# Three-slot image buffering for the patch convolution, with the third slot placed in a scratch region shared with setup constants

A Trainium2 kernel in raw Bass, reviewed for correctness before it was run.

## The reference

~~~python
import numpy as np
import jax
import jax.numpy as jnp
def _softmax(x, axis=-1):
    return jax.nn.softmax(x, axis=axis)
def _gelu(x):
    return jax.nn.gelu(x, approximate=True)
def _silu(x):
    return jax.nn.silu(x)
def _sigmoid(x):
    return jax.nn.sigmoid(x)
def _layernorm(x, axis=-1, eps=1e-05):
    m = jnp.mean(x, axis=axis, keepdims=True)
    v = jnp.var(x, axis=axis, keepdims=True)
    return (x - m) / jnp.sqrt(v + eps)
def _scatter_add(tgt, idx, src, axis=0):
    return tgt.at[idx].add(src)
def _segment_sum(src, seg, n):
    return jax.ops.segment_sum(src, seg, n)
kernel_name = 'mk_early_fusion_d1_tok_img512_r4_0fade8'
def setup_inputs(seed: int=0):
    np.random.seed(seed)
    _w = jnp.asarray
    def _rec_inputs():
        import jax
        import jax.numpy as jnp
        _rk = jax.random.key(seed)
        x = 7.57192e-06 + 1.00007 * jax.random.normal(jax.random.fold_in(_rk, 1), (64, 3, 224, 224), jnp.float32)
        txt = -1.28643e-11 + 0.999988 * jax.random.normal(jax.random.fold_in(_rk, 2), (64, 77, 128), jnp.float32)
        return (x, txt)
    x, txt = _rec_inputs()
    def _L0_tok_setup():
        import jax, jax.numpy as jnp
        import numpy as np
        DEPTH = 4
        HEADS = 8
        DIM = 128
        HID = 256
        P = 16
        IMG = 224
        GRID = IMG // P
        NPATCH = GRID * GRID
        NTOK = NPATCH + 1
        BATCH = 64
        EPS = 1e-05
        def layernorm(x, w, b):
            mu = jnp.mean(x, axis=-1, keepdims=True)
            var = jnp.mean(jnp.square(x - mu), axis=-1, keepdims=True)
            return (x - mu) * jax.lax.rsqrt(var + EPS) * w + b
        key = jax.random.key(seed)
        ks = jax.random.split(key, 12)
        s = 0.02
        inp = {'x': jax.random.normal(ks[0], (BATCH, 3, IMG, IMG), jnp.float32), 'conv_w': jax.random.normal(ks[1], (3 * P * P, DIM), jnp.float32) * s, 'conv_b': jnp.zeros((DIM,), jnp.float32), 'cls_token': jax.random.normal(ks[2], (1, 1, DIM), jnp.float32) * s, 'pos_embed': jax.random.normal(ks[3], (1, NTOK, DIM), jnp.float32) * s, 'ln1_w': jnp.ones((DEPTH, DIM), jnp.float32), 'ln1_b': jnp.zeros((DEPTH, DIM), jnp.float32), 'qkv_w': jax.random.normal(ks[4], (DEPTH, DIM, 3 * DIM), jnp.float32) * s, 'qkv_b': jnp.zeros((DEPTH, 3 * DIM), jnp.float32), 'proj_w': jax.random.normal(ks[5], (DEPTH, DIM, DIM), jnp.float32) * s, 'proj_b': jnp.zeros((DEPTH, DIM), jnp.float32), 'ln2_w': jnp.ones((DEPTH, DIM), jnp.float32), 'ln2_b': jnp.zeros((DEPTH, DIM), jnp.float32), 'fc1_w': jax.random.normal(ks[6], (DEPTH, DIM, HID), jnp.float32) * s, 'fc1_b': jnp.zeros((DEPTH, HID), jnp.float32), 'fc2_w': jax.random.normal(ks[7], (DEPTH, HID, DIM), jnp.float32) * s, 'fc2_b': jnp.zeros((DEPTH, DIM), jnp.float32), 'norm_w': jnp.ones((DIM,), jnp.float32), 'norm_b': jnp.zeros((DIM,), jnp.float32)}
        return inp
    _L0_tok_all = _L0_tok_setup()
    _L0_tok_in = {k: v for k, v in _L0_tok_all.items() if k in ('conv_w', 'conv_b', 'cls_token', 'pos_embed', 'ln1_w', 'ln1_b', 'qkv_w', 'qkv_b', 'proj_w', 'proj_b', 'ln2_w', 'ln2_b', 'fc1_w', 'fc1_b', 'fc2_w', 'fc2_b', 'norm_w', 'norm_b')}
    del _L0_tok_all
    def _L0_attn_setup():
        import jax, jax.numpy as jnp
        import numpy as np
        NUM_HEADS = 8
        key = jax.random.key(seed)
        k1, k2, k3 = jax.random.split(key, 3)
        B, N, C = (4, 512, 128)
        x = jax.random.normal(k1, (B, N, C), dtype=jnp.float32)
        q_w = jax.random.normal(k2, (C, C), dtype=jnp.float32) * 0.02
        kv_w = jax.random.normal(k3, (2 * C, C), dtype=jnp.float32) * 0.02
        return {'x': x, 'q_w': q_w, 'kv_w': kv_w}
    _L0_attn_all = _L0_attn_setup()
    _L0_attn_in = {k: v for k, v in _L0_attn_all.items() if k in ('q_w', 'kv_w')}
    del _L0_attn_all
    def _L0_ffn_setup():
        import jax, jax.numpy as jnp
        import numpy as np
        D = 128
        E = 8
        K = 2
        EXP = 4
        LN_EPS = 1e-05
        key = jax.random.key(seed)
        ks = jax.random.split(key, 8)
        B, T = (8, 512)
        Dh = D * EXP
        x = jax.random.normal(ks[0], (B, T, D), dtype=jnp.float32)
        ln_g = jnp.ones((D,), dtype=jnp.float32)
        ln_b = jnp.zeros((D,), dtype=jnp.float32)
        lim_r = np.sqrt(6.0 / (D + E)).astype(np.float32)
        w_r = jax.random.uniform(ks[1], (E, D), dtype=jnp.float32, minval=-lim_r, maxval=lim_r)
        b_r = jnp.zeros((E,), dtype=jnp.float32)
        lim1 = np.sqrt(6.0 / (D + Dh)).astype(np.float32)
        W1 = jax.random.uniform(ks[2], (E, D, Dh), dtype=jnp.float32, minval=-lim1, maxval=lim1)
        b1 = jnp.zeros((E, Dh), dtype=jnp.float32)
        W2 = jax.random.uniform(ks[3], (E, Dh, D), dtype=jnp.float32, minval=-lim1, maxval=lim1)
        b2 = jnp.zeros((E, D), dtype=jnp.float32)
        return {'x': x, 'ln_g': ln_g, 'ln_b': ln_b, 'w_r': w_r, 'b_r': b_r, 'W1': W1, 'b1': b1, 'W2': W2, 'b2': b2}
    _L0_ffn_all = _L0_ffn_setup()
    _L0_ffn_in = {k: v for k, v in _L0_ffn_all.items() if k in ('ln_g', 'ln_b', 'w_r', 'b_r', 'W1', 'b1', 'W2', 'b2')}
    del _L0_ffn_all
    return {'x': x, 'txt': txt, 'L0_tok_conv_w': _L0_tok_in['conv_w'], 'L0_tok_conv_b': _L0_tok_in['conv_b'], 'L0_tok_cls_token': _L0_tok_in['cls_token'], 'L0_tok_pos_embed': _L0_tok_in['pos_embed'], 'L0_tok_ln1_w': _L0_tok_in['ln1_w'], 'L0_tok_ln1_b': _L0_tok_in['ln1_b'], 'L0_tok_qkv_w': _L0_tok_in['qkv_w'], 'L0_tok_qkv_b': _L0_tok_in['qkv_b'], 'L0_tok_proj_w': _L0_tok_in['proj_w'], 'L0_tok_proj_b': _L0_tok_in['proj_b'], 'L0_tok_ln2_w': _L0_tok_in['ln2_w'], 'L0_tok_ln2_b': _L0_tok_in['ln2_b'], 'L0_tok_fc1_w': _L0_tok_in['fc1_w'], 'L0_tok_fc1_b': _L0_tok_in['fc1_b'], 'L0_tok_fc2_w': _L0_tok_in['fc2_w'], 'L0_tok_fc2_b': _L0_tok_in['fc2_b'], 'L0_tok_norm_w': _L0_tok_in['norm_w'], 'L0_tok_norm_b': _L0_tok_in['norm_b'], 'L0_attn_q_w': _L0_attn_in['q_w'], 'L0_attn_kv_w': _L0_attn_in['kv_w'], 'L0_ffn_ln_g': _L0_ffn_in['ln_g'], 'L0_ffn_ln_b': _L0_ffn_in['ln_b'], 'L0_ffn_w_r': _L0_ffn_in['w_r'], 'L0_ffn_b_r': _L0_ffn_in['b_r'], 'L0_ffn_W1': _L0_ffn_in['W1'], 'L0_ffn_b1': _L0_ffn_in['b1'], 'L0_ffn_W2': _L0_ffn_in['W2'], 'L0_ffn_b2': _L0_ffn_in['b2']}
def reference(x, txt, L0_tok_conv_w, L0_tok_conv_b, L0_tok_cls_token, L0_tok_pos_embed, L0_tok_ln1_w, L0_tok_ln1_b, L0_tok_qkv_w, L0_tok_qkv_b, L0_tok_proj_w, L0_tok_proj_b, L0_tok_ln2_w, L0_tok_ln2_b, L0_tok_fc1_w, L0_tok_fc1_b, L0_tok_fc2_w, L0_tok_fc2_b, L0_tok_norm_w, L0_tok_norm_b, L0_attn_q_w, L0_attn_kv_w, L0_ffn_ln_g, L0_ffn_ln_b, L0_ffn_w_r, L0_ffn_b_r, L0_ffn_W1, L0_ffn_b1, L0_ffn_W2, L0_ffn_b2):
    import jax
    import jax.numpy as jnp
    def _L0_tok_ref(x, conv_w, conv_b, cls_token, pos_embed, ln1_w, ln1_b, qkv_w, qkv_b, proj_w, proj_b, ln2_w, ln2_b, fc1_w, fc1_b, fc2_w, fc2_b, norm_w, norm_b):
        import jax, jax.numpy as jnp
        import numpy as np
        DEPTH = 4
        HEADS = 8
        DIM = 128
        HID = 256
        P = 16
        IMG = 224
        GRID = IMG // P
        NPATCH = GRID * GRID
        NTOK = NPATCH + 1
        BATCH = 64
        EPS = 1e-05
        def layernorm(x, w, b):
            mu = jnp.mean(x, axis=-1, keepdims=True)
            var = jnp.mean(jnp.square(x - mu), axis=-1, keepdims=True)
            return (x - mu) * jax.lax.rsqrt(var + EPS) * w + b
        B = x.shape[0]
        hd = DIM // HEADS
        scale = hd ** (-0.5)
        patches = x.reshape(B, 3, GRID, P, GRID, P)
        patches = patches.transpose(0, 2, 4, 1, 3, 5).reshape(B, NPATCH, 3 * P * P)
        tok = patches @ conv_w + conv_b
        cls = jnp.broadcast_to(cls_token, (B, 1, DIM))
        h = jnp.concatenate([cls, tok], axis=1) + pos_embed
        for i in range(DEPTH):
            y = layernorm(h, ln1_w[i], ln1_b[i])
            qkv = (y @ qkv_w[i] + qkv_b[i]).reshape(B, NTOK, 3, HEADS, hd)
            qkv = qkv.transpose(2, 0, 3, 1, 4)
            q, k, v = (qkv[0], qkv[1], qkv[2])
            attn = jax.nn.softmax(jnp.einsum('bhnd,bhmd->bhnm', q, k) * scale, axis=-1)
            o = jnp.einsum('bhnm,bhmd->bhnd', attn, v)
            o = o.transpose(0, 2, 1, 3).reshape(B, NTOK, DIM)
            h = h + (o @ proj_w[i] + proj_b[i])
            y = layernorm(h, ln2_w[i], ln2_b[i])
            y = jax.nn.gelu(y @ fc1_w[i] + fc1_b[i], approximate=False)
            h = h + (y @ fc2_w[i] + fc2_b[i])
        return layernorm(h, norm_w, norm_b)
    def _L0_attn_ref(x, q_w, kv_w):
        import jax, jax.numpy as jnp
        import numpy as np
        NUM_HEADS = 8
        B, N, C = x.shape
        H = NUM_HEADS
        D = C // H
        halfB = B // 2
        q = (x @ q_w.T).reshape(B, N, H, D)
        kv = (x @ kv_w.T).reshape(B, N, 2, H, D)
        k, v = (kv[:, :, 0], kv[:, :, 1])
        k = jnp.concatenate([k[halfB:], k[:halfB]], axis=0)
        v = jnp.concatenate([v[halfB:], v[:halfB]], axis=0)
        scores = jnp.einsum('bnhd,bmhd->bhnm', q, k) / jnp.sqrt(jnp.float32(C))
        prob = jax.nn.softmax(scores, axis=-1)
        out = jnp.einsum('bhnm,bmhd->bndh', prob, v).reshape(B, N, C)
        return out
    def _L0_ffn_ref(x, ln_g, ln_b, w_r, b_r, W1, b1, W2, b2):
        import jax, jax.numpy as jnp
        import numpy as np
        D = 128
        E = 8
        K = 2
        EXP = 4
        LN_EPS = 1e-05
        B, T, d = x.shape
        mu = jnp.mean(x, axis=-1, keepdims=True)
        var = jnp.mean(jnp.square(x - mu), axis=-1, keepdims=True)
        h = (x - mu) * jax.lax.rsqrt(var + LN_EPS) * ln_g + ln_b
        logits = jnp.einsum('btd,ed->bte', h, w_r) + b_r
        topk_vals, topk_idx = jax.lax.top_k(logits, K)
        gates = jax.nn.softmax(topk_vals, axis=-1)
        hf = h.reshape(B * T, d)
        hid = jax.nn.gelu(jnp.einsum('nd,edf->nef', hf, W1) + b1, approximate=False)
        expert_stack = jnp.einsum('nef,efd->ned', hid, W2) + b2
        idx_flat = topk_idx.reshape(B * T, K)
        gates_flat = gates.reshape(B * T, K)
        gathered = jnp.take_along_axis(expert_stack, idx_flat[:, :, None], axis=1)
        mixed = jnp.sum(gathered * gates_flat[:, :, None], axis=1).reshape(B, T, d)
        return x + mixed
    h = _L0_tok_ref(x, L0_tok_conv_w, L0_tok_conv_b, L0_tok_cls_token, L0_tok_pos_embed, L0_tok_ln1_w, L0_tok_ln1_b, L0_tok_qkv_w, L0_tok_qkv_b, L0_tok_proj_w, L0_tok_proj_b, L0_tok_ln2_w, L0_tok_ln2_b, L0_tok_fc1_w, L0_tok_fc1_b, L0_tok_fc2_w, L0_tok_fc2_b, L0_tok_norm_w, L0_tok_norm_b)
    h = jnp.concatenate([h, txt], axis=1)
    h = h + _L0_attn_ref(_layernorm(h, axis=-1), L0_attn_q_w, L0_attn_kv_w)
    h = h + _L0_ffn_ref(_layernorm(h, axis=-1), L0_ffn_ln_g, L0_ffn_ln_b, L0_ffn_w_r, L0_ffn_b_r, L0_ffn_W1, L0_ffn_b1, L0_ffn_W2, L0_ffn_b2)
    return h
_drawn_inputs = setup_inputs
def setup_inputs(seed=0):
    import zlib
    import numpy as np
    out = dict(_drawn_inputs(seed))
    spreads = {'L0_tok_conv_b': (0.0, 0.1),
     'L0_tok_ln1_w': (1.0, 0.6),
     'L0_tok_ln1_b': (0.0, 0.41),
     'L0_tok_qkv_b': (0.0, 0.1),
     'L0_tok_proj_b': (0.0, 0.1),
     'L0_tok_ln2_w': (1.0, 0.579),
     'L0_tok_ln2_b': (0.0, 0.528),
     'L0_tok_fc1_b': (0.0, 0.1),
     'L0_tok_fc2_b': (0.0, 0.1),
     'L0_tok_norm_w': (1.0, 0.2),
     'L0_tok_norm_b': (0.0, 0.1),
     'L0_ffn_ln_g': (1.0, 0.2),
     'L0_ffn_ln_b': (0.0, 0.1),
     'L0_ffn_b_r': (0.0, 0.1),
     'L0_ffn_b1': (0.0, 0.273),
     'L0_ffn_b2': (0.0, 0.1)}
    factors = {'L0_tok_cls_token': 8.0, 'L0_attn_q_w': 58.167}
    for name, (base, spread) in spreads.items():
        noise = np.random.default_rng([zlib.crc32(name.encode()), seed]).standard_normal(out[name].shape)
        drawn = base * np.exp(spread * noise) if base else spread * noise
        out[name] = jnp.asarray(drawn.astype(out[name].dtype))
    for name, factor in factors.items():
        out[name] = (out[name] * factor).astype(out[name].dtype)
    return out
~~~

## The kernel before

This version passed the check below.

Parts that the change does not touch are left out, as marked.

~~~python
from contextlib import ExitStack
import concourse.bass as bass
from concourse import mybir
F32 = mybir.dt.float32
BF16 = mybir.dt.bfloat16
F16 = mybir.dt.float16
ALU = mybir.AluOpType
ACT = mybir.ActivationFunctionType
AX = mybir.AxisListType
P = 128
BATCH = 64
HALF = BATCH // 2
DEPTH = 4
DIM = 128
HEADS = 8
HD = DIM // HEADS
HID = 256
IMG = 224
PATCH = 16
GRID = IMG // PATCH
NPATCH = GRID * GRID
NTOK = NPATCH + 1
TXT = 77
EXPERTS = 8
EHID = 512
EPS = 1e-5
RT = 99
NVIT = 2 * RT
NALL = TXT + NVIT
ROWS = (TXT, RT, RT)
PIX = PATCH // 2
CROWS = 3 * PATCH
SHIFT = 64
GROUP = 32
PAIRS = HEADS // 2
PART = 64
NPAD = 276
VBIAS = 9
SLOTS = 4
PAIRS_PER_PASS = 3
G_EXP = 19
G_ALL = G_EXP + 6
LEAD = 2
WSCALE = 64.0
XSCALE = 16.0
LAG = 2
PIECES = 2 * EXPERTS
STAGES = 4
def need(engine, semaphore, value):
    if not isinstance(value, int) or value > 0:
        engine.wait_ge(semaphore, value)
class Step:
    def __init__(self, i, u):
        if u >= SLOTS:
            i, u = i + 1, u - SLOTS
        elif u < 0:
            i, u = i - 1, u + SLOTS
        self.i, self.u = i, u
        self.n = i * SLOTS + u
        self.k = self.n if isinstance(i, int) else None
        self.sample = i * (SLOTS // 2) + (u // 2 + HALF * (u % 2))
    def at(self, d):
        return Step(self.i, self.u + d)
def job_order(spread):
    order = []
    for m in range(LEAD):
        order += [(name, m) for name in ("T", "Q", "K", "V", *spread)]
    order.append(("M", 0))
    for n in range(BATCH):
        if n + LEAD < BATCH:
            order.append(("T", n + LEAD))
        if n:
            order.append(("E0", n - 1))
        if n + LEAD < BATCH:
# ... lines 75 to 82 left out
INNER = 5
# ... lines 84 to 116 left out
        self.phase_jobs = len(self.jobs) // 2
        self.tail = 9 if cross else 4
        self.xn_ready = sem(tag + "xn_ready")
        self.job_done = [sem(tag + f"job_done{i}") for i in range(2)]
        self.job_taken = [sem(tag + f"job_taken{i}") for i in range(2)]
        self.hi_ready = sem(tag + "hi_ready")
        self.lo_ready = sem(tag + "lo_ready")
        self.plain_ready = sem(tag + "plain_ready")
        self.max_taken = sem(tag + "max_taken")
        self.score_ready = sem(tag + "score_ready")
        self.exp_ready = sem(tag + "exp_ready")
        self.pv_done = sem(tag + "pv_done")
        self.out_ready = sem(tag + "out_ready")
        self.link = sem(tag + "link")
        self.bias_added = sem(tag + "bias_added")
    def plain_at(self, s, w):
        return (self.slots if self.cross and s.u % 2 else self.even_slots)[w]
    def kv(self, s):
        return s.at(1 if s.u % 2 == 0 else -1) if self.cross else s
    def last_kv(self, s):
        return s.at(1) if self.cross and s.u % 2 == 0 else s
def fusion_kernel(nc, d, out):
    with ExitStack() as ctx:
        def sb(name, shape, dt=F32):
            return ctx.enter_context(nc.sbuf_tensor(name, shape, dt))
        def sem(name):
            return ctx.enter_context(nc.semaphore(name))
        h = sb("h", [P, BATCH * 3 * DIM])
        big = sb("big", [P, 2 * EXPERTS * EHID])
        words = SLOTS * HEADS * NPAD // 2
        qst_words = big[:, 0:words]
        qst = qst_words.bitcast(F16).rearrange("p (s h n) -> p s h n", s=SLOTS, h=HEADS)
        kst = big[:, words:words * 3 // 2].bitcast(F16).rearrange("p (s c n) -> p s c n", s=SLOTS, c=PAIRS)
        qk = big[:, words * 3 // 2:words * 3 // 2 + 4 * NALL].rearrange("p (s k n) -> p s k n", s=2, k=2)
        imgs = [big[:, s * GRID * IMG:(s + 1) * GRID * IMG] for s in range(2)]
        wparts = big[:, :].bitcast(F16).rearrange("p (w a c n) -> p w a c n", w=PIECES, a=2, c=4)
        att = sb("att", [P, 4 * BATCH * 3 * EXPERTS])
        wconv = att[:, 0:PIX * DIM].rearrange("p (q n) -> p q n", q=PIX)
        posb = att[:, PIX * DIM:PIX * DIM + 2 * DIM].rearrange("p (t n) -> p t n", t=2)
        parts32 = att[:, 2048:2048 + 16 * P]
        eT = att[:, PIX * DIM + 2 * DIM:PIX * DIM + 2 * DIM + 2 * NVIT].rearrange("p (s n) -> p s n", s=2)
        wqkv = sb("wqkv", [P, 3 * DIM])
        wproj = sb("wproj", [P, DIM])
        wfc1 = sb("wfc1", [P, HID])
        wfc2 = sb("wfc2", [P, 2, DIM])
        vec_a = sb("vec_a", [P, 5])
        vec_m = sb("vec_m", [P, 4])
        row_a = sb("row_a", [P, DIM])
        row_m = sb("row_m", [P, DIM])
        row_v = sb("row_v", [P, P])
        qbias = sb("qbias", [P, 1])
        wx = sb("wx", [P, 3 * DIM])
        norm_rows = sb("norm_rows", [P, 2, DIM])
        vec_f = sb("vec_f", [P, 2 + EXPERTS * 4])
        w_r = sb("w_r", [P, EXPERTS])
        b_r = sb("b_r", [P, EXPERTS])
        br2 = sb("br2", [P, 2 * EXPERTS])
        b2 = sb("b2", [P, DIM])
        ident = sb("ident", [P, P])
        identb = sb("identb", [P, P], BF16)
        parts = sb("parts", [P, 2, 2, PAIRS, P], F16)
        hilo = sb("hilo", [P, 2, 2, 2, NPAD], F16)
        rank = sb("rank", [P, EXPERTS])
        sel32 = sb("sel32", [P, HEADS])
        sel32_e = sb("sel32_e", [P, EXPERTS])
        sel = sb("sel", [P, HEADS, RT], BF16)
        eps = sb("eps", [P, 1])
        xn = sb("xn", [P, 2, 3, DIM])
        yT = sb("yT", [P, 2, NALL])
        vaug = sb("vaug", [P, SLOTS, 3, HEADS, GROUP])
        negm = sb("negm", [P, 2, 3, P], BF16)
        mT = sb("mT", [P, 2, NALL + 1], BF16)
        probs = sb("probs", [P, 4, 2 * NVIT])
        oT = sb("oT", [P, 2, NALL])
        rec = sb("rec", [P, 2, HEADS])
        on = sb("on", [P, 2 * DIM])
        onT = sb("onT", [P, NVIT])
        gT = att[:, 0:4 * NVIT].rearrange("p (s c n) -> p s c n", s=2, c=2)
        bn = sb("bn", [P, 2, 3, 6])
        ag = sb("ag", [P, 2, 3, 2])
        mv = sb("mv", [P, BATCH * 6])
        sd = sb("sd", [P, BATCH * 3])
        rs = sb("rs", [P, BATCH * 3])
        rr = sb("rr", [P, BATCH * 3])
        s1 = sb("s1", [P, BATCH * 3])
        s2 = sb("s2", [P, BATCH * 3])
        NG = BATCH * 3 * EXPERTS
        logit = att[:, 0:NG]
        gate = att[:, NG:2 * NG]
        ga = att[:, 2 * NG:3 * NG]
        gb = att[:, 3 * NG:4 * NG]
        top = probs[:, :, :].rearrange("p s n -> p (s n)")[:, 0:6 * BATCH * 3].rearrange("p (k n) -> p k n", k=6)
        old_v = vaug[:, :, :, :, :].rearrange("p s t h n -> p (s t h n)")
        stage = old_v[:, 0:STAGES * EHID].rearrange("p (s c n) -> p s c n", s=STAGES, c=4)
        hid = old_v[:, 0:8 * NALL].rearrange("p (s c n) -> p s c n", s=2, c=4)
        acc = old_v[:, 8 * NALL:10 * NALL].rearrange("p (s n) -> p s n", s=2)
        hid16 = [words.bitcast(F16).rearrange("p (a c n) -> p a c n", a=2, c=4)
                 for words in (ga[:, 0:4 * NALL], att[:, 2 * NG + 4 * NALL:2 * NG + 8 * NALL], logit[:, 0:4 * NALL],
                               probs[:, :, :].rearrange("p s n -> p (s n)")[:, 0:4 * NALL])]
        old_parts = parts[:, :, :, :, :].rearrange("p a b c n -> p (a b c n)")
        gsel = old_parts[:, 0:EXPERTS * P].rearrange("p (e n) -> p e n", e=EXPERTS)
        part_out = old_parts[:, EXPERTS * P:2 * EXPERTS * P].bitcast(F32)[:, 0:NALL]
        y16 = hilo[:, :, :, 0, :]
        gate16 = hilo[:, :, 0, 1, :]
        gates = att[:, 2 * NG + 8 * NALL:2 * NG + 10 * NALL].rearrange("p (s n) -> p s n", s=2)
        vec_y = sb("vec_y", [P, 2])
        gnow = wqkv[:, :].rearrange("p (t n) -> p t n", t=3)
        gateT = oT[0:EXPERTS, :, :]
        misc = [ctx.enter_context(nc.psum_tensor(f"misc{i}", [P, 512], F32)) for i in range(2)]
        plain = [ctx.enter_context(nc.psum_tensor(f"plain{i}", [P, 512], F32)) for i in range(2)]
        score = [ctx.enter_context(nc.psum_tensor(f"score{i}", [P, 512], F32)) for i in range(2)]
        outp = [ctx.enter_context(nc.psum_tensor(f"outp{i}", [P, 512], F32)) for i in range(2)]
        const_in = sem("const_in")
        txt_in = sem("txt_in")
        setup_v = sem("setup_v")
        img_in = [sem(f"img_in{i}") for i in range(2)]
        conv_done = sem("conv_done")
        conv_taken = sem("conv_taken")
        emb_done = sem("emb_done")
        emb_link = sem("emb_link")
        wa_in = sem("wa_in")
        wm_in = sem("wm_in")
        moe_in = [sem(f"moe_in{i}") for i in range(STAGES)]
        sd_ready = sem("sd_ready")
        rs_ready = sem("rs_ready")
        fold_v = sem("fold_v")
        fold_pe = sem("fold_pe")
        fold_done = sem("fold_done")
        m_xn = sem("m_xn")
        m_t = sem("m_t")
        m_y = sem("m_y")
        m_f1 = sem("m_f1")
        m_g = sem("m_g")
        m_f2 = sem("m_f2")
        m_bias = sem("m_bias")
        m_link = sem("m_link")
        n_xn = sem("n_xn")
        n_w = sem("n_w")
        n_h = sem("n_h")
        n_link = sem("n_link")
        r_xn = sem("r_xn")
        r_t = sem("r_t")
        r_y = sem("r_y")
        r_l = sem("r_l")
        r_done = sem("r_done")
        g_v = sem("g_v")
        g_exp = sem("g_exp")
        split_hi = sem("split_hi")
        split_p = sem("split_p")
        e_const = sem("e_const")
# ... lines 267 to 291 left out
        A = Attention(False, sem)
        X = Attention(True, sem)
# ... lines 294 to 301 left out
        QUEUED = 2
        CONSTS = 20
        WA, WM = 4, 4
        block = ctx.enter_context(nc.Block())
        @block.sync
        def _(sp):
            def const(dst, src):
                sp.dma_start(dst, src).then_inc(const_in, 16)
            sp.wait_ge(setup_v, 1)
            with nc.allow_non_contiguous_dma(reason="small rows of constants"):
                const(ident[:, :], d["c_ident"])
                const(parts32, d["c_parts"])
                const(rank[:, :], d["c_rank"].partition_broadcast(P))
                const(sel32[:, :], d["c_sel"])
                const(sel32_e[:, :], d["c_sel_e"])
                for half in range(2):
                    const(wconv[half * SHIFT:half * SHIFT + CROWS, :, :], d["conv_w"][half])
                const(on[0:RT, 0:DIM], d["pos"][0:RT, :])
                const(on[0:RT - 1, DIM:2 * DIM], d["pos"][RT:NTOK, :])
                const(probs[1:RT, 0, 0:DIM], d["conv_b"].partition_broadcast(RT - 1))
                const(probs[0:RT, 0, DIM:2 * DIM], d["conv_b"].partition_broadcast(RT))
                const(probs[0:1, 0, 0:DIM], d["cls"])
                const(wx[:, :], d["x_w"])
                for t in range(2):
                    const(norm_rows[0:RT, t, :], d["norm"][t].partition_broadcast(RT))
                const(vec_f[:, :], d["vec_f"])
                const(w_r[:, :], d["w_r"])
                const(b_r[0:RT, :], d["b_r"].partition_broadcast(RT))
                const(b2[0:EXPERTS, :], d["b2"])
                const(eps[:, :], d["c_eps"])
            sp.dma_start(h[0:TXT, :].rearrange("p (b t n) -> p b t n", b=BATCH, t=3)[:, :, 0, :],
                         d["txt"].rearrange("b p n -> p b n")).then_inc(txt_in, 16)
            def load_image(b, slot):
                img = imgs[slot].rearrange("p (g w) -> p g w", g=GRID)
                for half in range(2):
                    lo = half * SHIFT
                    sp.dma_start(img[lo:lo + CROWS, :, 0:IMG - half * PIX],
                                 d["x"][bass.ds(b * 3, 3), :, :, half * PIX:IMG]
                                 .rearrange("c p g w -> (c p) g w")).then_inc(img_in[slot], 16)
            for b in range(2):
                load_image(b, b)
            with sp.Fori(1, HALF) as i:
                for u in range(2):
                    sp.wait_ge(conv_done, i * 2 + (u - 1))
                    load_image(i * 2 + u, u)
            def load_attention(l):
                sp.dma_start(wqkv[:, :], d["qkv_w"][bass.ds(l, 1)].rearrange("o k n -> (o k) n")).then_inc(wa_in, 16)
                sp.dma_start(wproj[:, :], d["proj_w"][bass.ds(l, 1)].rearrange("o k n -> (o k) n")).then_inc(wa_in, 16)
                sp.dma_start(vec_a[:, :], d["vec"][bass.ds(l, 1), :, 0:5].rearrange("o k n -> (o k) n")).then_inc(wa_in, 16)
                sp.dma_start(row_a[0:RT, :], d["rows"][bass.ds(l * 2, 1), :].broadcast_to([RT, DIM])).then_inc(wa_in, 16)
            def load_mlp(l):
                sp.dma_start(wfc1[:, :], d["fc1_w"][bass.ds(l, 1)].rearrange("o k n -> (o k) n")).then_inc(wm_in, 16)
                sp.dma_start(wfc2[:, :, :], d["fc2_w"][bass.ds(l, 1)].rearrange("o (c k) n -> (o k) c n", c=2)).then_inc(wm_in, 16)
                sp.dma_start(vec_m[:, :], d["vec"][bass.ds(l, 1), :, 5:VBIAS].rearrange("o k n -> (o k) n")).then_inc(wm_in, 16)
                sp.dma_start(row_m[0:RT, :], d["rows"][bass.ds(l * 2 + 1, 1), :].broadcast_to([RT, DIM])).then_inc(wm_in, 16)
            with nc.allow_non_contiguous_dma(reason="small rows of constants"):
                load_attention(0)
                load_mlp(0)
                with sp.Fori(1, DEPTH) as l:
                    sp.wait_ge(A.link, l * (A.tail * BATCH))
                    load_attention(l)
                    sp.wait_ge(m_link, l * (4 * BATCH))
                    load_mlp(l)
            sp.wait_ge(X.link, X.tail * BATCH)
            for w in range(PIECES):
                if w >= STAGES:
                    sp.wait_ge(split_p, w - STAGES + 1)
                e, which = w // 2, w % 2
                src = d["w2"][e].rearrange("(c k) n -> k c n", c=4) if which else d["w1"][e].rearrange("k (c n) -> k c n", c=4)
                sp.dma_start(stage[:, w % STAGES, :, :], src).then_inc(moe_in[w % STAGES], 16)
            with sp.Fori(0, BATCH) as b:
                sp.wait_ge(e_h, b + 1)
                for t, lo, rows in ((0, NTOK, TXT), (1, 0, RT), (2, RT, RT - 1)):
                    sp.dma_start(out[bass.ds(b, 1), lo:lo + rows, :].rearrange("o p n -> (o p) n"),
                                 h_tile(b, t, rows)).then_inc(out_done, 16)
            sp.wait_ge(out_done, 16 * 3 * BATCH)
        @block.tensor
        def _(pe):
            pe.wait_ge(const_in, 16 * CONSTS)
            pe.wait_ge(setup_v, 2)
            def conv(b, u, first):
                pe.wait_ge(img_in[u], (b + (2 - u)) * (8 * QUEUED))
                if not first:
                    pe.wait_ge(conv_taken, b - 1)
                img = imgs[u].rearrange("p (g x q) -> p g x q", g=GRID, q=PATCH)
                for q in range(PIX):
                    mm = pe.matmul(misc[u][:, 0:NPATCH], wconv[0:SHIFT + CROWS, q, :],
                                   img[0:SHIFT + CROWS, :, :, q], start=(q == 0), stop=(q == PIX - 1))
                mm.then_inc(conv_done, 1)
            def embed(b, u, first):
                pe.wait_ge(conv_taken, b + 1)
                if not first:
                    pe.wait_ge(emb_link, b * 4 - 7)
                for t in range(2):
                    mm = pe.transpose(plain[u][0:RT, t * DIM:(t + 1) * DIM],
                                      eT[:, u, t * RT:(t + 1) * RT], ident[:, :])
                mm.then_inc(emb_done, 1)
            conv(0, 0, True)
            conv(1, 1, True)
            embed(0, 0, True)
            embed(1, 1, True)
            with pe.Fori(1, HALF) as i:
                conv(i * 2, 0, False)
                conv(i * 2 + 1, 1, False)
                embed(i * 2, 0, False)
                embed(i * 2 + 1, 1, False)
            def project(T, s, base, names, wq, wk, wv):
                y = yT[:, s.u % 2, :]
                for name in names:
                    bank, at = bank_of(T, name, s)
                    pe.wait_ge(T.job_taken[bank], base * T.phase_jobs + (at + 1))
                    if name == "T":
                        pe.wait_ge(T.xn_ready, base * BATCH + s.n + 1)
                        for t, (_, rows, _, col) in enumerate(T.tiles):
                            mm = pe.transpose(misc[bank][:, col:col + rows], xn[0:rows, s.u % 2, t, :],
                                              ident[0:rows, 0:rows])
                    elif name == "V":
                        for t, (_, rows, _, col) in enumerate(T.tiles):
                            mm = pe.matmul(misc[bank][0:rows, t * DIM:(t + 1) * DIM], y[:, col:col + rows], wv,
                                           start=True, stop=True)
                    else:
                        if name == "Q":
                            tbank, tat = bank_of(T, "T", s)
                            pe.wait_ge(T.job_taken[tbank], base * T.phase_jobs + (tat + 2))
                        mm = pe.matmul(misc[bank][:, 0:T.nq], wq if name == "Q" else wk, y[:, 0:T.nq],
                                       start=True, stop=True)
                    mm.then_inc(T.job_done[bank], 1)
            def spread(T, s, base, name):
                bank, at = bank_of(T, name, s)
                pe.wait_ge(T.job_taken[bank], base * T.phase_jobs + (at + 1))
                pe.wait_ge(T.lo_ready, base * BATCH + s.n + 1)
                side = "qk".index(name[0])
                for j in range(T.cpj):
                    for part in range(2):
                        mm = pe.matmul(misc[bank][:, j * T.nq:(j + 1) * T.nq],
                                       parts[:, side, part, int(name[1]) * T.cpj + j, :],
                                       hilo[:, s.u % 2, part, side, 0:T.nq], start=(part == 0), stop=(part == 1))
                mm.then_inc(T.job_done[bank], 1)
            def spread_taken(T, s, base, names):
                for name in names:
# ... lines 442 to 463 left out
            def score_unit(T, s, base, w):
# ... lines 465 to 472 left out
                pe.matmul(score[w % 2][0:rows, 0:T.hpu * T.nq], kst[:, T.kv(s).u, h0 // 2, col:col + rows],
                          qst[:, s.u, h0:h0 + T.hpu, 0:T.nq], start=True, stop=False)
                for j in range(T.hpu):
                    mm = pe.matmul(score[w % 2][0:rows, j * T.nq:(j + 1) * T.nq], sel[:, h0 + j, 0:rows],
                                   mT[:, s.u % 2, 0:T.nq], start=False, stop=(j == T.hpu - 1))
                mm.then_inc(T.score_ready, 1)
            def value_unit(T, s, base, w):
# ... lines 480 to 523 left out
            def attention(T, base, w_all):
# ... lines 525 to 564 left out
                for u in range(SLOTS):
                    step(Step(0, u))
                with pe.Fori(1, BATCH // SLOTS - 1) as i:
                    for u in range(SLOTS):
                        step(Step(i, u))
# ... lines 570 to 573 left out
            def mlp(l):
                def turn(n, u):
# ... lines 576 to 583 left out
                    mm.then_inc(m_t, 1)
                def fc1(n, u, first=False):
                    pe.wait_ge(m_y, l * BATCH + n + 1)
                    if not first:
# ... lines 588 to 591 left out
                    mm.then_inc(m_f1, 1)
                def fc2(n, u, first=False):
                    pe.wait_ge(m_g, l * BATCH + n + 1)
                    if not first:
# ... lines 596 to 604 left out
                for n in range(2):
                    turn(n + 2, n)
                    fc1(n + 1, (n + 1) % 2, n == 0)
                    fc2(n, n, True)
                with pe.Fori(0, (HALF - 2) // PAIRS_PER_PASS) as i:
                    for k in range(2 * PAIRS_PER_PASS):
                        n = i * (2 * PAIRS_PER_PASS) + (k + 2)
# ... lines 612 to 616 left out
                fc2(BATCH - 1, 1)
            with pe.Fori(0, DEPTH) as l:
                pe.wait_ge(wa_in, l * (16 * WA) + 16 * WA)
                pe.wait_ge(fold_v, l + 1)
# ... lines 621 to 625 left out
            attention(X, 0, wx)
            def turn_all(bank, slot, done):
                for t, (_, rows, _, col) in enumerate(X.tiles):
                    mm = pe.transpose(misc[bank][:, col:col + rows], xn[0:rows, slot, t, :], ident[0:rows, 0:rows])
                mm.then_inc(done, 1)
            def router_turn(n, u, first=False):
                pe.wait_ge(r_xn, n + 1)
                if not first:
                    pe.wait_ge(r_y, n - 1)
                turn_all(u, u, r_t)
            def router(n, u, first=False):
                pe.wait_ge(r_y, n + 1)
                if not first:
# ... lines 639 to 647 left out
            router(1, 1, True)
            with pe.Fori(0, (HALF - 2) // PAIRS_PER_PASS) as i:
                for k in range(2 * PAIRS_PER_PASS):
                    n = i * (2 * PAIRS_PER_PASS) + (k + 2)
# ... lines 652 to 656 left out
            PASSES = ((0, 0), (0, 1), (1, 0))
# ... lines 658 to 691 left out
            def turn_back(n, u):
# ... lines 693 to 695 left out
                mm.then_inc(e_back, 1)
            def experts(n, u, first=False, last=False):
                pe.wait_ge(e_ylo, n + 1)
                for e in range(EXPERTS):
# ... lines 700 to 720 left out
            experts(1, 1)
            with pe.Fori(1, HALF - 1) as i:
                for u in range(2):
                    experts(i * 2 + u, u)
# ... lines 725 to 730 left out
        def _(act):
            act.wait_ge(const_in, 16 * CONSTS)
            act.wait_ge(setup_v, 2)
            with act.Fori(0, HALF) as i:
                for u in range(2):
                    act.wait_ge(conv_done, i * 2 + (u + 1))
                    act.activation(eT[:, u, 1:1 + NPATCH], misc[u][:, 0:NPATCH], ACT.Copy).then_inc(conv_taken, 1)
            def deviation(src):
# ... lines 739 to 811 left out
            def attention(T, base):
                for m in range(LEAD):
                    take_turned(T, Step(0, m), base)
                    take_projection(T, Step(0, m), base, False)
                    take_value(T, Step(0, m), base)
                    for name in T.act_takes:
# ... lines 818 to 842 left out
                for u in range(SLOTS):
                    step(Step(0, u))
                with act.Fori(1, BATCH // SLOTS - 1) as i:
                    for u in range(SLOTS):
                        step(Step(i, u))
# ... lines 848 to 851 left out
            def mlp(l):
# ... lines 853 to 864 left out
                gelu(0, 0)
                with act.Fori(0, HALF - 1) as i:
                    for u in range(2):
                        norm(i * 2 + (u + 2), u)
# ... lines 869 to 871 left out
            deviation(variances)
            with act.Fori(0, DEPTH) as l:
                act.wait_ge(fold_done, l + 1)
                attention(A, l)
# ... lines 876 to 888 left out
            def router_norm(n, u):
                act.wait_ge(r_t, n + 1)
                act.activation(yT[:, u, 0:NALL], misc[u][:, 0:NALL], ACT.Identity, bias=vec_f[:, 1:2],
                               scale=vec_f[:, 0:1]).then_inc(r_y, 1)
            with act.Fori(0, HALF) as i:
                for u in range(2):
                    router_norm(i * 2 + u, u)
# ... lines 896 to 901 left out
            def copy_gates(g, e):
                act.wait_ge(e_gb, g + 1)
                need(act, e_part, g - 1)
                act.activation(gates[:, e % 2, :], misc[1][:, 0:NALL], ACT.Copy).then_inc(e_gc, 1)
            def experts(n, u, first=False, last=False):
                for e in range(EXPERTS):
                    g = n * 8 + e
# ... lines 909 to 911 left out
                        act.activation(hid[:, e % 2, c, :], (plain + score)[c][:, 0:NALL], ACT.Gelu,
                                       bias=vec_f[:, 2 + 4 * e + c:3 + 4 * e + c], scale=1.0 / (XSCALE * WSCALE)).then_inc(e_g, 1)
                    if e >= LAG or not first:
                        copy_gates(g - LAG, e)
                    if e == 3 and not last:
                        expert_norm(n + 1, 1 - u)
            act.wait_ge(e_const, 2)
            act.wait_ge(split_p, PIECES)
            expert_norm(0, 0)
            experts(0, 0, first=True)
            experts(1, 1)
            with act.Fori(1, HALF - 1) as i:
                for u in range(2):
                    experts(i * 2 + u, u)
            experts(BATCH - 2, 0)
            experts(BATCH - 1, 1, last=True)
            for e in range(EXPERTS - LAG, EXPERTS):
                copy_gates((BATCH - 1) * 8 + e, e)
        @block.vector
        def _(dve):
            dve.memset(big[32:64, 0:2 * GRID * IMG], 0.0)
            dve.memset(wconv[32:64, :, :], 0.0)
            dve.memset(on[:, :], 0.0).then_inc(setup_v, 1)
            dve.memset(vaug[:, :, :, :, :], 1.0)
            dve.memset(negm[:, :, :, :], 0.0)
            dve.memset(mv[:, :], 1.0)
            dve.memset(eT[:, :, :], 0.0)
            dve.memset(rec[:, :, :], 0.0)
            dve.memset(bn[:, :, :, :], 0.0)
            for T in (A, X):
                for free in (*T.job_taken, T.out_ready):
                    dve.sem_inc(free, 1)
            dve.wait_ge(const_in, 16 * CONSTS)
            dve.tensor_copy(identb[:, :], ident[:, :])
            dve.tensor_copy(parts[:, :, :, :, :].rearrange("p a b c n -> p (a b c n)"), parts32)
            dve.tensor_copy(sel[:, :, :], sel32[:, :].unsqueeze(2).to_broadcast([P, HEADS, RT]))
            dve.tensor_tensor(posb[0:RT, :, :], on[0:RT, :].rearrange("p (t n) -> p t n", t=2),
                              probs[0:RT, 0, 0:2 * DIM].rearrange("p (t n) -> p t n", t=2),
                              ALU.add).then_inc(setup_v, 1)
            dve.wait_ge(setup_v, 2)
            dve.wait_ge(txt_in, 16)
            def stats_rows(b, tiles, link, v, slot=0):
                dve.wait_ge(link, v)
                dve.sem_inc(passed_v, 1)
                for t in tiles:
                    ins = dve.bn_stats(bn[0:ROWS[t], slot, t, :], h_tile(b, t))
                ins.then_inc(link, 1)
            def stats_joined(tiles, link, v, slot=0):
                dve.wait_ge(link, v)
                dve.sem_inc(passed_v, 1)
                for t in tiles:
                    ins = dve.bn_aggr(ag[0:ROWS[t], slot, t, :], bn[0:ROWS[t], slot, t, :])
                ins.then_inc(link, 1)
            def stats_kept(b, tiles, link, v, slot=0):
                dve.wait_ge(link, v)
                dve.sem_inc(passed_v, 1)
                if len(tiles) == 3:
                    dve.tensor_copy(mv[0:TXT, bass.ds(b * 6, 2)], ag[0:TXT, slot, 0, :])
                    tiles = tiles[1:]
                t0, rows = tiles[0], ROWS[tiles[0]]
                dve.tensor_copy(mv[0:rows, bass.ds(b * 6 + 2 * t0, 2 * len(tiles))],
                                ag[0:rows, slot, t0:t0 + len(tiles), :].rearrange("p t s -> p (t s)")).then_inc(link, 1)
            def stats(b, tiles, link, v):
                stats_rows(b, tiles, link, v)
                stats_joined(tiles, link, v + 1)
                stats_kept(b, tiles, link, v + 2)
            with dve.Fori(0, HALF) as i:
                for u in range(2):
                    b = i * 2 + u
# ... lines 981 to 984 left out
            def invert(count):
                dve.wait_ge(sd_ready, count)
                dve.reciprocal(rs[0:RT, :], sd[0:RT, :]).then_inc(rs_ready, 1)
                dve.wait_ge(rs_ready, count)
            def normalise(b, slot, tiles, scale):
                for k, t in enumerate(tiles):
                    ins = dve.tensor_scalar(xn[0:ROWS[t], slot, k, :], h_tile(b, t), mean(b, t), stat(scale, b, t),
                                            ALU.subtract, ALU.mult)
                return ins
# ... lines 994 to 1063 left out
            def attention(T, base):
                for m in range(LEAD):
                    norm_rows_of(T, Step(0, m), base, False)
                for m in range(LEAD):
                    high_part(T, Step(0, m), base)
# ... lines 1069 to 1113 left out
                for u in range(SLOTS):
                    step(Step(0, u))
                with dve.Fori(1, BATCH // SLOTS - 1) as i:
                    for u in range(SLOTS):
                        step(Step(i, u))
# ... lines 1119 to 1129 left out
            def mlp(l):
# ... lines 1131 to 1138 left out
                def pair(a, ahead=2):
# ... lines 1140 to 1151 left out
                    stats_kept(b, tiles, m_link, v + 7, 1)
                norm(0, 0, False)
                norm(1, 1, False)
                norm(2, 0)
                with dve.Fori(0, (HALF - 2) // PAIRS_PER_PASS) as i:
                    for k in range(PAIRS_PER_PASS):
                        pair(i * (2 * PAIRS_PER_PASS) + 2 * k)
# ... lines 1159 to 1161 left out
            dve.memset(qst_words, 0.0)
            with dve.Fori(0, DEPTH) as l:
                dve.wait_ge(wa_in, l * (16 * WA) + 16 * WA)
                dve.tensor_scalar(row_v[:, :], ident[:, :], 0.0, vec_a[:, 4:5], ALU.mult, ALU.add)
# ... lines 1166 to 1195 left out
            def final_pair(a):
                final_norm(a + 2)
                final_norm(a + 3)
                final_stats(a)
            with dve.Fori(0, (HALF - 2) // PAIRS_PER_PASS) as i:
                for k in range(PAIRS_PER_PASS):
                    final_pair(i * (2 * PAIRS_PER_PASS) + 2 * k)
# ... lines 1203 to 1236 left out
            link(ins)
            router_rows(0, 0, False)
            router_rows(1, 1, False)
            router_rows(2, 0)
            router_logits(0, 0)
            with dve.Fori(0, (HALF - 2) // PAIRS_PER_PASS) as i:
                for k in range(2 * PAIRS_PER_PASS):
                    n = i * (2 * PAIRS_PER_PASS) + (k + 1)
# ... lines 1245 to 1254 left out
            L, G, TA, TB = cube(logit), cube(gate), cube(ga), cube(gb)
# ... lines 1256 to 1314 left out
            def complete_rows(n):
# ... lines 1316 to 1318 left out
                dve.tensor_tensor(h_image(n), misc[0][0:RT, DIM:3 * DIM], h_image(n), ALU.add).then_inc(e_h, 1)
            def experts(n, u, first=False, last=False):
                for e in range(EXPERTS):
                    for k in range(0, 4, 2):
# ... lines 1323 to 1354 left out
            experts(1, 1)
            with dve.Fori(1, HALF - 1) as i:
                for u in range(2):
                    experts(i * 2 + u, u)
# ... lines 1359 to 1364 left out
        def _(pool):
# ... lines 1366 to 1379 left out
            def attention(T, base):
# ... lines 1381 to 1387 left out
                for u in range(SLOTS):
                    step(Step(0, u))
                with pool.Fori(1, BATCH // SLOTS - 1) as i:
                    for u in range(SLOTS):
                        step(Step(i, u))
                for u in range(SLOTS):
                    step(Step(BATCH // SLOTS - 1, u))
            with pool.Fori(0, DEPTH) as l:
                pool.wait_ge(fold_done, l + 1)
                attention(A, l)
                pool.wait_ge(wm_in, l * (16 * WM) + 16 * WM)
                pool.sem_inc(passed_p, 1)
                with pool.Fori(0, BATCH) as b:
                    pool.wait_ge(m_xn, l * BATCH + b + 1)
                    add_bias(b, row_m[0:RT, :]).then_inc(m_bias, 1)
            def final_affine(b):
# ... lines 1404 to 1411 left out
                pool.tensor_tensor(image, image, norm_rows[0:RT, 1, :].unsqueeze(1).to_broadcast(wide),
                                   ALU.add).then_inc(n_h, 1)
            with pool.Fori(0, HALF // 2) as i:
                for k in range(4):
                    final_affine(i * 4 + k)
# ... lines 1417 to 1425 left out
            def low_input(n, u):
                pool.wait_ge(e_yhi, n + 1)
                pool.tensor_tensor(y16[:, u, 1, 0:NALL], yT[:, u, 0:NALL], y16[:, u, 0, 0:NALL],
                                   ALU.subtract).then_inc(e_ylo, 1)
            def experts(n, u, last=False):
                for e in range(EXPERTS):
                    for k in range(0, 4, 2):
# ... lines 1433 to 1439 left out
            experts(1, 1)
            with pool.Fori(1, HALF - 1) as i:
                for u in range(2):
                    experts(i * 2 + u, u)
            experts(BATCH - 2, 0)
            experts(BATCH - 1, 1, last=True)
def kernel(**inputs):
# ... lines 1447 to 1453 left out
    cols += [t["ln2_w"], t["ln2_b"], t["fc1_b"][:, 0:DIM], t["fc1_b"][:, DIM:HID]]
    conv = t["conv_w"].reshape(CROWS, 2, PIX, DIM).transpose(1, 0, 2, 3)
    row = np.arange(P)
    feature = (row // PART) * HD + row % HD
    piece = row % PART // HD
    parts = np.zeros((P, 2, 2, PAIRS, P), np.float32)
    for side, wanted in enumerate((piece % 2, piece // 2)):
        for part in range(2):
            for pair in range(PAIRS):
                parts[pair * 2 * HD + feature, side, part, pair, row] = wanted == part
    laid = {
        "x": a["x"].reshape(BATCH * 3, GRID, PATCH, IMG).transpose(0, 2, 1, 3),
        "txt": a["txt"],
        "conv_w": conv,
        "conv_b": t["conv_b"],
        "cls": t["cls_token"].reshape(1, DIM),
# ... lines 1470 to 1485 left out
        "c_ident": np.eye(P, dtype=np.float32),
        "c_parts": parts.reshape(P, 16 * P),
        "c_sel": (np.arange(P)[:, None] == np.arange(HEADS)[None]).astype(np.float32),
        "c_sel_e": (np.arange(P)[:, None] % GROUP == np.arange(EXPERTS)[None]).astype(np.float32)
# ... lines 1490 to 1492 left out
    }
    nc = bacc.Bacc("TRN2", target_bir_lowering=False, num_devices=1)
    arrays, args = {}, {}
    for name, array in laid.items():
        array = np.ascontiguousarray(array)
        arrays[f"in_{name}"] = array
        args[name] = nc.dram_tensor(f"in_{name}", array.shape, mybir.dt.from_np(array.dtype), kind="ExternalInput").ap()
    out = nc.dram_tensor("out_0", (BATCH, NTOK + TXT, DIM), F32, kind="ExternalOutput").ap()
# ... lines 1501 to 1504 left out
~~~

## The change

The patch-embedding phase used two image buffers, so an image load had to wait for the convolution two images back, the previous reader of its buffer. The change adds a third buffer in the tail of `att`, unrolls the load and convolution loops by six so that image slot (modulo 3) and PSUM bank (modulo 2) are both static, and lets loads run one image further ahead. The third buffer overlaps the staged `parts32` constants, so a new semaphore `parts_v` holds the loads until those constants have been copied out and the unused partitions have been zeroed.

~~~diff
--- before.py
+++ after.py
@@ -36,8 +36,9 @@
 PART = 64
 NPAD = 276
 VBIAS = 9
 SLOTS = 4
+IMAGES = 6
 PAIRS_PER_PASS = 3
 G_EXP = 19
 G_ALL = G_EXP + 6
 LEAD = 2
@@ -147,14 +148,15 @@
         qst_words = big[:, 0:words]
         qst = qst_words.bitcast(F16).rearrange("p (s h n) -> p s h n", s=SLOTS, h=HEADS)
         kst = big[:, words:words * 3 // 2].bitcast(F16).rearrange("p (s c n) -> p s c n", s=SLOTS, c=PAIRS)
         qk = big[:, words * 3 // 2:words * 3 // 2 + 4 * NALL].rearrange("p (s k n) -> p s k n", s=2, k=2)
-        imgs = [big[:, s * GRID * IMG:(s + 1) * GRID * IMG] for s in range(2)]
         wparts = big[:, :].bitcast(F16).rearrange("p (w a c n) -> p w a c n", w=PIECES, a=2, c=4)
         att = sb("att", [P, 4 * BATCH * 3 * EXPERTS])
         wconv = att[:, 0:PIX * DIM].rearrange("p (q n) -> p q n", q=PIX)
         posb = att[:, PIX * DIM:PIX * DIM + 2 * DIM].rearrange("p (t n) -> p t n", t=2)
         parts32 = att[:, 2048:2048 + 16 * P]
+        imgs = [*(big[:, s * GRID * IMG:(s + 1) * GRID * IMG] for s in range(2)),
+                att[:, 4 * BATCH * 3 * EXPERTS - GRID * IMG:]]
         eT = att[:, PIX * DIM + 2 * DIM:PIX * DIM + 2 * DIM + 2 * NVIT].rearrange("p (s n) -> p s n", s=2)
         wqkv = sb("wqkv", [P, 3 * DIM])
         wproj = sb("wproj", [P, DIM])
         wfc1 = sb("wfc1", [P, HID])
@@ -228,9 +230,10 @@
         outp = [ctx.enter_context(nc.psum_tensor(f"outp{i}", [P, 512], F32)) for i in range(2)]
         const_in = sem("const_in")
         txt_in = sem("txt_in")
         setup_v = sem("setup_v")
-        img_in = [sem(f"img_in{i}") for i in range(2)]
+        img_in = [sem(f"img_in{i}") for i in range(3)]
+        parts_v = sem("parts_v")
         conv_done = sem("conv_done")
         conv_taken = sem("conv_taken")
         emb_done = sem("emb_done")
         emb_link = sem("emb_link")
@@ -337,14 +340,18 @@
                     lo = half * SHIFT
                     sp.dma_start(img[lo:lo + CROWS, :, 0:IMG - half * PIX],
                                  d["x"][bass.ds(b * 3, 3), :, :, half * PIX:IMG]
                                  .rearrange("c p g w -> (c p) g w")).then_inc(img_in[slot], 16)
-            for b in range(2):
+            sp.wait_ge(parts_v, 2)
+            for b in range(3):
                 load_image(b, b)
-            with sp.Fori(1, HALF) as i:
-                for u in range(2):
-                    sp.wait_ge(conv_done, i * 2 + (u - 1))
-                    load_image(i * 2 + u, u)
+            with sp.Fori(0, (BATCH - 4) // IMAGES) as i:
+                for k in range(IMAGES):
+                    b = i * IMAGES + (k + 3)
+                    sp.wait_ge(conv_done, b - 2)
+                    load_image(b, k % 3)
+            sp.wait_ge(conv_done, BATCH - 3)
+            load_image(BATCH - 1, (BATCH - 1) % 3)
             def load_attention(l):
                 sp.dma_start(wqkv[:, :], d["qkv_w"][bass.ds(l, 1)].rearrange("o k n -> (o k) n")).then_inc(wa_in, 16)
                 sp.dma_start(wproj[:, :], d["proj_w"][bass.ds(l, 1)].rearrange("o k n -> (o k) n")).then_inc(wa_in, 16)
                 sp.dma_start(vec_a[:, :], d["vec"][bass.ds(l, 1), :, 0:5].rearrange("o k n -> (o k) n")).then_inc(wa_in, 16)
@@ -378,34 +385,39 @@
         @block.tensor
         def _(pe):
             pe.wait_ge(const_in, 16 * CONSTS)
             pe.wait_ge(setup_v, 2)
-            def conv(b, u, first):
-                pe.wait_ge(img_in[u], (b + (2 - u)) * (8 * QUEUED))
+            def conv(b, u, slot, loads, first=False):
+                pe.wait_ge(img_in[slot], loads * (16 * QUEUED))
                 if not first:
                     pe.wait_ge(conv_taken, b - 1)
-                img = imgs[u].rearrange("p (g x q) -> p g x q", g=GRID, q=PATCH)
+                img = imgs[slot].rearrange("p (g x q) -> p g x q", g=GRID, q=PATCH)
                 for q in range(PIX):
                     mm = pe.matmul(misc[u][:, 0:NPATCH], wconv[0:SHIFT + CROWS, q, :],
                                    img[0:SHIFT + CROWS, :, :, q], start=(q == 0), stop=(q == PIX - 1))
                 mm.then_inc(conv_done, 1)
-            def embed(b, u, first):
+            def embed(b, u, first=False):
                 pe.wait_ge(conv_taken, b + 1)
                 if not first:
                     pe.wait_ge(emb_link, b * 4 - 7)
                 for t in range(2):
                     mm = pe.transpose(plain[u][0:RT, t * DIM:(t + 1) * DIM],
                                       eT[:, u, t * RT:(t + 1) * RT], ident[:, :])
                 mm.then_inc(emb_done, 1)
-            conv(0, 0, True)
-            conv(1, 1, True)
-            embed(0, 0, True)
-            embed(1, 1, True)
-            with pe.Fori(1, HALF) as i:
-                conv(i * 2, 0, False)
-                conv(i * 2 + 1, 1, False)
-                embed(i * 2, 0, False)
-                embed(i * 2 + 1, 1, False)
+            for b in range(2):
+                conv(b, b, b, 1, True)
+            for b in range(2):
+                embed(b, b, True)
+            with pe.Fori(0, (BATCH - 4) // IMAGES) as i:
+                for k in range(0, IMAGES, 2):
+                    for u in range(2):
+                        conv(i * IMAGES + (k + u + 2), u, (k + u + 2) % 3, i * (IMAGES // 3) + ((k + u + 2) // 3 + 1))
+                    for u in range(2):
+                        embed(i * IMAGES + (k + u + 2), u)
+            for b in range(BATCH - 2, BATCH):
+                conv(b, b % 2, b % 3, b // 3 + 1)
+            for b in range(BATCH - 2, BATCH):
+                embed(b, b % 2)
             def project(T, s, base, names, wq, wk, wv):
                 y = yT[:, s.u % 2, :]
                 for name in names:
                     bank, at = bank_of(T, name, s)
@@ -942,9 +954,11 @@
                 for free in (*T.job_taken, T.out_ready):
                     dve.sem_inc(free, 1)
             dve.wait_ge(const_in, 16 * CONSTS)
             dve.tensor_copy(identb[:, :], ident[:, :])
-            dve.tensor_copy(parts[:, :, :, :, :].rearrange("p a b c n -> p (a b c n)"), parts32)
+            dve.tensor_copy(parts[:, :, :, :, :].rearrange("p a b c n -> p (a b c n)"), parts32).then_inc(parts_v, 1)
+            dve.wait_ge(parts_v, 1)
+            dve.memset(imgs[2][32:64, :], 0.0).then_inc(parts_v, 1)
             dve.tensor_copy(sel[:, :, :], sel32[:, :].unsqueeze(2).to_broadcast([P, HEADS, RT]))
             dve.tensor_tensor(posb[0:RT, :, :], on[0:RT, :].rearrange("p (t n) -> p t n", t=2),
                               probs[0:RT, 0, 0:2 * DIM].rearrange("p (t n) -> p t n", t=2),
                               ALU.add).then_inc(setup_v, 1)
~~~

## The check

The check is the build for the chip, then a run in the instruction-level simulator with its race detector on. The run must end, and the outputs must be finite and agree with the reference within bounds. The ways it can end:

A. it passes
B. a data race: two accesses to the same memory (SBUF, PSUM or DRAM) that nothing orders, a PSUM bank conflict among them
C. a semaphore race: a wait that different increments can meet, or an increment or clear that is not ordered with a wait and can change what the wait sees
D. deadlock or hang: instructions wait on each other for ever, whether the build finds the cycle, the simulator stops, or the run times out
E. NaN or inf turns up in an output or on the way
F. wrong values: finite, but they differ from the reference by more than the check allows
G. a read of memory that was never written or still holds another tile's data, or an access out of bounds
H. the build refuses the kernel: no space, an operand or instruction that the hardware rules do not allow, or a check of the builder such as low-precision accumulation
I. the chip stops the program with an error

## The review, before the run

**Placement of the third slot.** `att` has 4·64·3·8 = 6144 columns and an image takes 14·224 = 3136, so `imgs[2]` is columns 3008–6143. In this phase `wconv` is 0–1023, `posb` 1024–1279, `eT` 1280–1675 and `parts32` 2048–4095. Only `parts32` overlaps. The other users of the region (`gate`, `ga`, `gb`, `hid16`, `gates`) belong to the router and expert phases, long after the last convolution. `gT` stops at column 791.

**Overlap with `parts32`.** The order is a chain:
- The constant DMA finishes before DVE passes `dve.wait_ge(const_in, 16 * CONSTS)`. The constants count to 20, all issued before SP's new wait, so there is no cycle.
- DVE copies to `parts` and increments `parts_v`. It then waits for 1, which orders the memset behind the copy's reads on the same engine.
- The memset raises `parts_v` to 2, and SP runs `sp.wait_ge(parts_v, 2)` before any image load.

Both the copy's reads and the memset therefore precede the image writes. Only DVE increments `parts_v`, and its second increment follows its own wait.

**Uninitialised reads.** The matmul reads partitions 0–111. The DMAs fill 0–47 and 64–111, and the memset of 32–63 covers 48–63. PE's read of those zeros is ordered through `parts_v`, SP, the DMA and `img_in[2]`. The shifted half leaves columns 216–223 unwritten. The highest column read is 13·16+7 = 215.

**SP loop.** There are (64−4)//6 = 10 trips, with b = 6i+k+3 running from 3 to 62, then 63 separately. The slot `k % 3` equals b mod 3. The wait `conv_done >= b - 2` means conv(b−3), the previous reader of that slot, has finished. For b = 63 the wait is 61, and conv(60) was the last reader of slot 0. Loads per slot are 22, 21 and 21.

**PE loop.** It runs 0 and 1, then 6i+k+u+2 covering 2–61, then 62 and 63, so each image runs once. k is even, so b mod 2 equals u. The slot is (k+u+2) % 3. The load number 2i + (k+u+2)//3 + 1 equals b//3 + 1. Each load adds 32 to `img_in[slot]` and the wait is `loads * (16 * QUEUED)` = 32·loads. For b = 62 that is 21 loads in slot 2, and for b = 63 it is 22 in slot 0, matching SP's counts.

**Semaphore sharing.** The next load into a slot starts only after the convolution that waited for the previous one has completed. A later load's partial increments therefore cannot satisfy an earlier `img_in` wait. The Trainium skill's DMA page warns of exactly this case of two in-flight DMAs on one semaphore. The two half-image DMAs share one semaphore, but the wait asks for their full sum.

**PSUM and downstream.** `misc[u]` is still guarded by `conv_taken >= b - 1`, and `plain[u]` by `emb_link >= b*4 - 7`. The order conv, conv, embed, embed is unchanged, so the ACT and DVE loops see the same counts. DVE's later clear of `qst_words` sits after the embedding loop. Its last `emb_done` follows conv(63), and every image DMA was consumed before then.

**Deadlock.** conv(2) needs the third initial load. Load 3 needs conv(0). At every step PE has a loaded image before SP needs PE's next completion.

**Build.** Two more semaphores leave the total below the 256 on the core, of which some are reserved. The memset starts at partition 32. Twelve dynamic DMAs per SP trip use the same address form as before. The open-ended slice `att[:, ...:]` is ordinary indexing. Numerics are unchanged, since the same matmuls run on the same data.

The place that deserves least trust is the overlap of `imgs[2]` with `parts32`, together with any use of that region in lines left out. The visible chain closes it.

Chances: A 92%, B 2.5%, C 1%, D 1%, E 0.5%, F 1%, G 0.5%, H 1.3%, I 0.2%.

Forecast: A

## The result

The version passed the check.

## Why

The pass rests on four places. The slips named below are worked from the code and were not run.

**The overlap with the setup constants.** `att` has 6144 columns, so `att[:, 4 * BATCH * 3 * EXPERTS - GRID * IMG:]` is columns 3008–6143. `parts32` is columns 2048–4095, so 1088 columns are shared. The order is a chain:
- The constant DMAs land before DVE passes `dve.wait_ge(const_in, 16 * CONSTS)`.
- The copy out of `parts32` raises `parts_v` to 1, and DVE waits for that before `dve.memset(imgs[2][32:64, :], 0.0)`.
- The memset raises `parts_v` to 2, and SP passes `sp.wait_ge(parts_v, 2)` before any image load.

If SP had waited for 1, the load of image 2 could write partitions 32–47 while the memset was still clearing them. With no wait on SP, the load could also overwrite `parts32` before it was copied. With no `dve.wait_ge(parts_v, 1)`, no semaphore would separate the copy's reads from the memset's writes.

**Partitions that no image DMA fills.** The matmul reads partitions 0–111, and the DMAs fill 0–47 and 64–111. The new slot lies outside the first memset, which covers only `big`, so it needs its own clear for 48–63. Without it, columns 4096–6143 there would never have been written. The zero weights that the memset of `wconv[32:64]` leaves in partitions 48–63 would not rescue this read of memory that was never written. No image DMA writes columns 216–223 of each image row in the shifted half, but the highest column read is 13·16 + 7 = 215.

**Slots and counts.** Six is a common multiple of three image slots and two PSUM banks, so both indices are fixed for each unrolled position. SP loads 0–2, then 6i + k + 3, which is 3–62 over ten trips, then 63. PE convolves 0–1, then 2–61, then 62–63.

Load b waits for `conv_done` at b − 2, the count once conv(b − 3), the slot's previous reader, is done. A wait one lower would allow a load over an image still being read.

The PE wait is 32 · (b // 3 + 1). The expression `i * (IMAGES // 3) + ((k + u + 2) // 3 + 1)` gives this for every b from 2 to 61. The tail gives 21 loads in slot 2 for b = 62 and 22 in slot 0 for b = 63. One load too many in that expression would make PE wait for a load that SP holds back until PE finishes.

The next load of a slot starts only after the convolution that waited for the last one. Its increments therefore cannot meet an older wait.

**PSUM and `eT`.** `misc[u]` keeps `conv_taken` at b − 1 and `plain[u]` keeps `emb_link` at 4b − 7. ACT refills `eT[:, u]` after `conv_done` alone. That is safe because embed(b − 2) stands before conv(b) in PE's order, in the loop and in the tail. A rewrite that ran a third convolution before its embeds would have broken this.

**Not settled.** Nothing shown gives timings, so the gain from the third slot is unknown. The DVE loop over embeddings is partly left out, so its part in ordering `dve.memset(qst_words, 0.0)` is not visible; the run passed with it. All three first loads wait for `parts_v`, although only slot 2 needs it; the cost of that was not measured.

## On a chip

No chip run is shown. The constant and image loads are ordered by DMA semaphores waited on at their full count, which the Trainium skill's page "DMA: Bandwidth & Descriptors" says is the value at which all the data has landed. Whether the third slot shortens the phase on a chip is open.

## The review in hindsight

The forecast was right. The deciding step was to turn the slices into column numbers, find that `imgs[2]` meets only `parts32` among the buffers live in that phase, and follow `parts_v` from the copy through the memset to SP. The second was to check `conv_done >= b - 2` and the load number b // 3 + 1 against both loops and both tails.

Two arguments were thinner than they looked. The line "so the ACT and DVE loops see the same counts" does not name the reuse of `eT[:, u]`. ACT's writes to it wait only on `conv_done`, so its safety depends on embed(b − 2) standing before conv(b) on PE. The deadlock paragraph also ends in a general claim; the full chain through `conv_taken` and `emb_link` was not written out. Neither changed the outcome.

## What to carry to other kernels

When a buffer is added inside scratch space that setup data still uses, turn every slice into column numbers. Then follow a chain from each reader of the old data, through any clearing, to the first writer of the new. Check too that the new slot gets the same clearing of unfilled partitions as the old ones. When the slot count and the bank count differ, unroll by a common multiple and check wait values against load counts for the prologue, the loop and the tail.
